# A change to a kernel

A Trainium2 kernel in Tile. Each change is traced through the code before it is run; then its result is given, and at the end why.

## The inputs

From the reference program:

~~~python
kernel_name = 'mk_adaln_d1_jaxref_r4_9b2dc8'
~~~

The reference program's inputs, by name, type and shape:

~~~text
L0_attn_x: float32 [4, 512, 512]
L0_attn_ln1_g: float32 [512]
L0_attn_ln1_b: float32 [512]
L0_attn_ln2_g: float32 [512]
L0_attn_ln2_b: float32 [512]
L0_attn_tm_decay: float32 [512]
L0_attn_tm_first: float32 [512]
L0_attn_tm_mk: float32 [1, 1, 512]
L0_attn_tm_mv: float32 [1, 1, 512]
L0_attn_tm_mr: float32 [1, 1, 512]
L0_attn_Wk: float32 [512, 512]
L0_attn_Wv: float32 [512, 512]
L0_attn_Wr: float32 [512, 512]
L0_attn_Wo: float32 [512, 512]
L0_attn_cm_mk: float32 [1, 1, 512]
L0_attn_cm_mr: float32 [1, 1, 512]
L0_attn_Wkey: float32 [2048, 512]
L0_attn_Wval: float32 [512, 2048]
L0_attn_Wcr: float32 [512, 512]
L0_ffn_Wsh_up: float32 [2, 512, 256]
L0_ffn_Wsh_down: float32 [2, 256, 512]
L0_ffn_Wrt_up: float32 [16, 512, 256]
L0_ffn_Wrt_down: float32 [16, 256, 512]
L0_ffn_W_router: float32 [512, 16]
L0_c: float32 [4, 512]
L0_wmod: float32 [512, 3072]
~~~

## The kernel

This version passes the check below. Parts that the changes do not touch are left out, as marked.

~~~python
from contextlib import ExitStack
import concourse.bass as bass
import concourse.tile as tile
from concourse import mybir
from concourse.masks import make_identity
from concourse._compat import with_exitstack
F32 = mybir.dt.float32
I32 = mybir.dt.int32
AF = mybir.ActivationFunctionType
ALU = mybir.AluOpType
AX = mybir.AxisListType
P = 128
B, T, H = 4, 512, 512
NT = T // P
NK = H // P
FF = 4 * H
NF = FF // P
NG = FF // H
D = 256
ND = D // P
E_SH, E_RT = 2, 16
# ... lines 22 to 34 stand in the diff
(SA, CA, GA, SB, CB, GB) = range(6)
@with_exitstack
def adaln_block(
    ctx: ExitStack,
    tc: tile.TileContext,
    x: bass.AP,
    c_t: bass.AP,
    w_mod: bass.AP,
    vecs: bass.AP,
    wk_t: bass.AP,
    wv_t: bass.AP,
    wr_t: bass.AP,
    wo_t: bass.AP,
    wkey_t: bass.AP,
    wval_t: bass.AP,
    wcr_t: bass.AP,
    sh_up: bass.AP,
    sh_down: bass.AP,
    rt_up: bass.AP,
    rt_down: bass.AP,
    w_router: bass.AP,
    out: bass.AP,
):
    tc_guard = tc.manual_schedule(engines={getattr(mybir.EngineType, e) for e in ("PE", "DVE", "Activation", "Pool", "SP")})
    ctx.enter_context(tc_guard)
    nc = tc.nc
    SMALL = dict(allow_small_or_imprecise_dtypes=True)
    const = ctx.enter_context(tc.tile_pool(name="const", bufs=1))
    wpool = ctx.enter_context(tc.tile_pool(name="w", bufs=8))
    tpool = ctx.enter_context(tc.tile_pool(name="t", bufs=N_ROW_TILES))
    stat = ctx.enter_context(tc.tile_pool(name="stat", bufs=8))
    dram = ctx.enter_context(tc.tile_pool(name="dram", bufs=1, space=bass.MemoryType.DRAM))
# ... lines 67 to 73 stand in the diff
    def load_w(src, name, parts=1):
        w = w_tile(name)
        n = NK // parts
        rows = src.rearrange("(k p) o -> p k o", p=P)
        for i in range(parts):
            nc.sync.dma_start(w[:, i * n : (i + 1) * n, :], rows[:, i * n : (i + 1) * n, :])
        return w
    def load_mod(i, parts=1):
        return load_w(w_mod[:, i * H : (i + 1) * H], f"wmod_{i}", parts)
    def load_x(b, t, name):
        xt = row_tile(name)
        nc.sync.dma_start(xt, x[b, t * P : (t + 1) * P, :])
        return xt
    cs = const.tile([P, NK, B], F32, tag="cs", name="cs")
    nc.sync.dma_start(cs, c_t)
    vec = const.tile([P, 10, NK], F32, tag="vec", name="vec")
# ... lines 90 to 96 left out
    ident = const.tile([P, P], F32, tag="ident", name="ident")
    make_identity(nc, ident)
    minus_half = const.tile([P, 1], F32, tag="mhalf", name="minus_half")
    nc.gpsimd.memset(minus_half, -0.5)
    ones = const.tile([P, H], F32, tag="ones", name="ones")
    nc.gpsimd.memset(ones, 1.0)
    cs_wide = const.tile([P, NK, 32], F32, tag="cs_wide", name="cs_wide")
    nc.gpsimd.memset(cs_wide, 0.0)
    csig = const.tile([P, NK, B], F32, tag="csig", name="csig")
# ... lines 106 to 108 left out
    warm = bank("ps_warm", "acc")
    for i in range(N_WARM):
        nc.tensor.matmul(warm, ident, ones, start=(i == 0), stop=(i == N_WARM - 1))
    mod_d = dram.tile([6, B, H], F32, tag="mod", name="mod_d")
    def mod_products(rows):
        ps = bank(f"ps_mod_{rows[0]}", "acc")
        for k in range(NK):
            for j, i in enumerate(rows):
                nc.tensor.matmul(
# ... lines 118 to 122 left out
                    tile_position=(0, 32 * j),
                )
        return ps
    def mod_rows(rows, ps):
        row = row_tile(f"row_{rows[0]}")
        n_gates = sum(i in (GA, GB) for i in rows)
        if n_gates:
            at = slice(0, 32 * n_gates)
# ... lines 131 to 134 left out
        for j, i in enumerate(rows):
            at = slice(32 * j, 32 * j + B)
# ... lines 137 to 141 left out
    def spread(i, b):
        t = row_tile(f"mod_{i}_{b}")
        nc.sync.dma_start(t, mod_d[i, b : b + 1, :].broadcast_to([P, H]))
        return t
    def spread_first(i):
        ps = bank(f"ps_first_{i}", "ps")
# ... lines 148 to 176 left out
        nc.scalar.activation(n, src, AF.Identity, scale=rstd, bias=nm)
        return n
    def turned(xn, k, name, tag):
        ps = bank(f"ps_t_{name}_{k}", tag)
# ... lines 181 to 185 left out
        nc.scalar.activation(hT, ps, AF.Identity, scale=vec[:, gain, k : k + 1], bias=vec[:, bias, k : k + 1])
# ... lines 187 to 189 left out
        nc.scalar.activation(t, hT, AF.Copy, scale=vec[:, m, k : k + 1])
# ... lines 191 to 209 left out
    def mix_steps(xn, gain, bias, mixes, out, name, tag):
        ps = turned(xn, 0, name, tag)
        late = []
        yield
        for k in range(NK):
            ready, late = late, []
# ... lines 216 to 227 left out
    def time_front(b):
        xt = x1s[b]
# ... lines 230 to 254 left out
        yield from mix_steps(xn, LN1_G, LN1_B, (MK, MV, MR), time_mixes[b], f"ln1_{b}", "acc")
    def channel_front(b, tag):
        xt = x1s[b]
        s, xn = {}, {}
        for half in (0, 2, 4):
# ... lines 260 to 298 left out
        nc.scalar.activation(e2, ps_k, AF.Relu, scale=-1.0, bias=over[:, 1, m : m + 1])
        nc.scalar.activation(e1, ps_k, AF.Relu, bias=over[:, 0, m : m + 1])
        nc.scalar.activation(e2, e2, AF.Exp, scale=-1.0)
        nc.scalar.activation(e1, e1, AF.Exp, scale=-1.0)
        nc.scalar.activation(e1, e1, AF.Copy, scale=0.0)
# ... lines 304 to 312 left out
        nc.scalar.activation(er, ps_r, AF.Exp, scale=-1.0)
# ... lines 314 to 320 left out
        ps = bank(f"ps_k_{b}_{m}")
# ... lines 322 to 327 left out
        ps = bank(f"ps_v_{b}_{m}", tag)
# ... lines 329 to 334 left out
        ps = bank(f"ps_r_{b}_{m}")
# ... lines 336 to 346 left out
    def time_first():
        b = 0
        rws[b] = []
        xt = x1s[b]
# ... lines 351 to 392 left out
        rows = (GA, GB, CB, SB)
        ps = mod_products(rows)
# ... lines 395 to 415 left out
    def load_keys(b, p):
        lo = wpool.tile([P, 4, H], F32, tag="w", name=f"keys_{b}_{p}_lo")
        hi = wpool.tile([P, 4, H], F32, tag="w", name=f"keys_{b}_{p}_hi")
        blocks = [lo[:, i, :] for i in range(4)] + [hi[:, i, :] for i in range(3)]
        keys[b, p] = [t.rearrange("p (k f) -> p k f", k=NK // 2) for t in blocks]
        if b == 0:
            for i, f, h in ((A11, 0, 0), (A12, 0, 1), (S3, 1, 0), (A22, 1, 1)):
                at = f * (FF // 2) + p * HT
                rows = wkey_t[h * HT : (h + 1) * HT, at : at + HT]
# ... lines 425 to 436 left out
    def keep_keys(p):
        lo, hi = loaded.pop(p)
# ... lines 439 to 443 left out
    def load_quarter(b, q):
# ... lines 445 to 447 left out
        else:
            i, j = divmod(q, 2)
            rows = wval_t[i * (FF // 2) : (i + 1) * (FF // 2), j * HT : (j + 1) * HT]
            nc.sync.dma_start(w, rows.rearrange("(k p) o -> p k o", p=P))
        return w
    def value_sums():
        def load(n):
            t = [row_tile(f"wsum_{n}_{q}", (P, 2, HT)) for q in range(4)]
            for q in range(4):
                i, j = divmod(q, 2)
                at = i * (FF // 2) + n * 2 * P
                rows = wval_t[at : at + 2 * P, j * HT : (j + 1) * HT]
                nc.sync.dma_start(t[q], rows.rearrange("(k p) o -> p k o", p=P))
            return t
        def store(n, t):
            at = slice(n * 2 * HT, (n + 1) * 2 * HT)
# ... lines 464 to 481 left out
    def front_and_sums():
        sums = value_sums()
        next(sums)
        for i, _ in enumerate(channel_front(0, "acc")):
# ... lines 486 to 488 left out
        drain(gate_terms(0))
        yield
        drain(sums)
# ... lines 492 to 498 left out
    def channel_mix(b):
# ... lines 500 to 529 left out
        def gate(i, j, v, out):
            nc.scalar.activation(out, v, AF.Sigmoid)
            both = out.rearrange("p (t o) -> p t o", t=2)
            row = ga[:, None, j * HT : (j + 1) * HT].broadcast_to([P, 2, HT])
# ... lines 534 to 538 left out
        X = bank(f"ps_gx_{b}", "acc")
        gate_product(X, left["A11"], gate_block(0, 0), True)
        g1 = copied("g1", X)
# ... lines 542 to 597 left out
        for p in range(N_PAIR):
            k = keys.pop((b, p))
            X = bank(f"ps_kx_{b}_{p}", "acc")
# ... lines 601 to 633 left out
        def product(q, acts, ps, fresh, done=None, mid=None):
            w = quarters.pop((b, q))
            for half in range(2):
# ... lines 637 to 652 left out
                if done is not None:
# ... lines 654 to 657 left out
        def result(i, j, part):
            sr = srs[i, j]
            nc.vector.tensor_mul(sr, sr, part)
# ... lines 661 to 663 left out
        X = bank(f"ps_x_{b}", "acc")
        get(2)
        yield from product(Q11, a11, X, True, minus(a11, a21, a11), late)
        c1 = copied("c1", X)
        Y = bank(f"ps_y_{b}", "acc")
        get(3)
        yield from product(T2, a11, Y, True)
        u2 = row_tile(f"u2_{b}")
        nc.vector.tensor_add(u2, c1, Y)
        Z = bank(f"ps_z_{b}", "acc")
# ... lines 674 to 678 left out
        yield from product(Q21, a12, X, False, minus(a12, a12, a11))
        result(0, 0, X)
        get(6)
        yield from product(T3, a21, Y, False)
        nc.vector.tensor_add(c5, c5, Y)
        result(1, 1, c5)
        if b + 1 < B:
            load_keys(b + 1, 0)
            gas[b + 1] = spread(GA, b + 1)
        yield from product(Q22, a12, Z, False)
        nc.vector.tensor_add(u2, u2, Z)
        result(0, 1, u2)
        yield from product(T4, a22, Y, False)
# ... lines 692 to 710 stand in the diff
    def table(name, n=NT):
        return stat.tile([P, n, E_RT], F32, tag=name, name=name, bufs=1)
    def channel_back(b):
        last = b == B - 1
        cb, sb = spread(CB, b), spread(SB, b)
        xt = x1s[b]
        s, xn = {}, {}
        def pause(n):
            for _ in range(n if last else 0):
                yield
        def m(t):
            xn[t] = row_tile(f"h3r_{b}_{t}")
            modulated(xn[t], xt[t], s[t], cb, sb)
# ... lines 724 to 726 left out
        def chunk(k, ps):
            h = row_tile(f"h3_{b}_{k}", (P, T))
            if last and k % 2:
                nc.vector.tensor_copy(h, ps)
            else:
                nc.scalar.activation(h, ps, AF.Copy)
            h3s[b].append(h)
        for t in range(NT):
            s[t] = statistics(xt[t], f"ln3_{b}_{t}")
# ... lines 736 to 743 left out
        if not last:
            yield
        if last:
            pss = [bank(f"ps_t_ln3_{b}_{k}", "acc") for k in range(NK)]
            for t in range(NT):
                for k in range(NK):
                    nc.tensor.transpose(pss[k][:, t * P : (t + 1) * P], xn[t][:, k * P : (k + 1) * P], ident)
# ... lines 751 to 755 left out
        else:
            for half in (0, 2):
                pss = [turned(xn, k, f"ln3_{b}", "ps") for k in (half, half + 1)]
# ... lines 759 to 762 left out
        ps = bank(f"ps_l_{b}")
# ... lines 764 to 775 left out
        wide = [P, NT, E_RT]
        tiles = slice(b * NT, (b + 1) * NT)
        def widened(t):
            return t[:, :, None].broadcast_to(wide)
        def each(t):
            return t[:, None, :].broadcast_to(wide)
        logits = table("logits")
        nc.vector.tensor_reduce(
            logits,
            ps_l.rearrange("p (t k e) -> p t k e", t=NT, k=NK)[:, :, :, :E_RT].rearrange("p t k e -> p t e k"),
            AX.X,
            ALU.add,
        )
        red, total, probs = small("red", NT), small("total", NT), table("probs")
        nc.vector.tensor_reduce(red, logits, AX.X, ALU.max)
        nc.vector.tensor_tensor(probs, logits, widened(red), ALU.subtract)
        nc.scalar.activation(probs, probs, AF.Exp)
        yield
        nc.vector.tensor_reduce(total, probs, AX.X, ALU.add)
        nc.vector.reciprocal(total, total)
        nc.vector.tensor_tensor(probs, probs, widened(total), ALU.mult)
        for i in range(TOP):
            top, pick = gates[:, i, tiles], picks[i][:, tiles, :]
            nc.vector.tensor_reduce(top, probs, AX.X, ALU.max)
            nc.vector.tensor_tensor(pick, probs, widened(top), ALU.is_equal)
            nc.vector.tensor_tensor(pick, pick, each(order), ALU.mult)
            rank = small("rank", NT)
            nc.vector.tensor_reduce(rank, pick, AX.X, ALU.max)
            nc.vector.tensor_tensor(pick, pick, widened(rank), ALU.is_equal)
            if i == 0:
                nc.vector.scalar_tensor_tensor(probs, pick, -2.0, probs, ALU.mult, ALU.add)
        both = table("both")
        nc.vector.tensor_add(both, picks[0][:, tiles, :], picks[1][:, tiles, :])
        yield
        yield from pause(1)
        ps_n = bank(f"ps_n_{b}")
        W = NT * E_RT
        for j, mat in enumerate((ones[:, :P], ahead)):
            nc.tensor.matmul(ps_n[:, j * W : (j + 1) * W], mat, both.rearrange("p t e -> p (t e)"), start=True, stop=True)
        yield
# ... lines 816 to 866 stand in the diff
            for t in range(NT):
                n = b * NT + t
                nc.vector.tensor_scalar(
                    at_row[i][:, t, :], ramp, row_of[:, i, t : t + 1], number[:, n : n + 1], ALU.is_equal, ALU.mult
                )
# ... lines 872 to 897 stand in the diff
                        stop=(i == TOP - 1 and t == NT - 1),
# ... lines 899 to 943 stand in the diff
        wd = w[:, NK * D :].rearrange("p (k h) -> p k h", k=ND)
        return wu, wd
    def load_shared(e):
        wu, wd = expert_tile(f"wsh_{e}")
        nc.sync.dma_start(wu, sh_up[e].rearrange("(k p) d -> p k d", p=P))
        nc.sync.dma_start(wd, sh_down[e].rearrange("(k p) h -> p k h", p=P))
        return wu, wd
    def shared_up(b, halves=False):
        mids[b] = []
        for wu, _ in shared:
            for m in range(ND):
                ps = bank(f"ps_up_sh_{b}_{len(mids[b])}")
                for k in range(NK):
                    nc.tensor.matmul(
                        ps, wu[:, k, m * P : (m + 1) * P], h3s[b][k], start=(k == 0), stop=(k == NK - 1)
                    )
                    if halves and k % 2:
                        yield
                act = row_tile(f"mid_{b}_{len(mids[b])}", (P, T))
                nc.scalar.activation(act, ps, AF.Gelu)
                mids[b].append(act)
                if not halves:
                    yield
        h3s[b] = None
    def down_products(b, t, ps, js):
        for j in js:
            nc.tensor.matmul(
                ps,
                mids[b][j][:, t * P : (t + 1) * P],
                shared[j // ND][1][:, j % ND, :],
# ... lines 974 to 976 left out
    def scaled_onto(b, t, part):
        add = row_tile(f"add_{b}_{t}")
        nc.vector.tensor_mul(add, part, gbs[b])
        nc.vector.tensor_add(x1s[b][t], x1s[b][t], add)
    def down_bank(b, t):
        return bank(f"ps_down_sh_{b}_{t}", "acc")
    def shared_down(b, halves=False):
        for t in range(NT):
            ps = down_bank(b, t)
            if halves:
                down_products(b, t, ps, (0, 1))
                yield
                down_products(b, t, ps, (2, 3))
                yield
            else:
                down_products(b, t, ps, range(4))
# ... lines 993 to 1015 stand in the diff
            nc.tensor.transpose(ps[:, k * P : (k + 1) * P], xg[:, k * P : (k + 1) * P], ident)
        xt = row_tile(f"xt_{s}", (P, NK, P))
        nc.vector.tensor_copy(xt.rearrange("p k t -> p (k t)"), ps)
        return s, xt, wu, wd
    def up(s, xt, wu, wd):
        ps = bank(f"ps_up_{s}")
        for k in range(NK):
            nc.tensor.matmul(ps[:, :D], xt[:, k, :], wu[:, k, :], start=(k == 0), stop=(k == NK - 1))
        act = row_tile(f"act_{s}", (P, D))
        nc.scalar.activation(act, ps[:, :D], AF.Gelu)
        return s, act, wd
    def turn_mid(s, act, wd):
        ps = bank(f"ps_at_{s}", "acc")
        for j in range(ND):
            nc.tensor.transpose(ps[:, j * P : (j + 1) * P], act[:, j * P : (j + 1) * P], ident)
        at = row_tile(f"at_{s}", (P, ND, P))
        nc.vector.tensor_copy(at.rearrange("p k t -> p (k t)"), ps[:, : ND * P])
        return s, at, wd
    def down(s, at, wd):
        ps = bank(f"ps_down_{s}", "acc")
        for j in range(ND):
            nc.tensor.matmul(ps, at[:, j, :], wd[:, j, :], start=(j == 0), stop=(j == ND - 1))
# ... lines 1038 to 1057 stand in the diff
        got[b, t] = []
        for c in range(TOP):
            y = row_tile(f"y_{c}_{n}")
# ... lines 1061 to 1080 stand in the diff
        nc.sync.dma_start(out[b, t * P : (t + 1) * P, :], x1s[b][t])
    def weave(main, back, plan=()):
        plan = iter(plan)
        for _ in main:
            for _ in range(next(plan, 1)):
                next(back, None)
    def drain(back):
        for _ in back:
            pass
    def chained(*parts):
        for p in parts:
            yield from p()
    inv = const.tile([P, 5, NK], F32, tag="inv", name="inv")
    nc.vector.tensor_scalar(inv, vec[:, MK : CR + 1, :], -1.0, 1.0, ALU.mult, ALU.add)
    over = const.tile([P, 2, NK], F32, tag="over", name="over")
    nc.vector.tensor_scalar(over[:, 0, :], vec[:, FIRST, :], -NEG, None, ALU.add)
    nc.vector.tensor_scalar(over[:, 1, :], vec[:, FIRST, :], -1.0, NEG, ALU.mult, ALU.add)
    first = time_first()
    next(first)
    order = const.tile([P, E_RT], F32, tag="order", name="order")
    nc.gpsimd.iota(order, pattern=[[-1, E_RT]], base=E_RT, channel_multiplier=0, **SMALL)
    ramp = const.tile([P, P], F32, tag="ramp", name="ramp")
    nc.gpsimd.iota(ramp, pattern=[[1, P]], base=0, channel_multiplier=0, **SMALL)
# ... lines 1104 to 1111 stand in the diff
    )
    square = [P, E_RT, E_RT]
    upto = const.tile(square, F32, tag="upto", name="upto")
    nc.gpsimd.affine_select(
        upto,
        ones[:, 0:1, None].broadcast_to(square),
        pattern=[[1, E_RT], [-1, E_RT]],
        base=0,
        channel_multiplier=0,
        compare_op=ALU.is_ge,
        fill=0.0,
    )
    router = const.tile([P, NK, 32], F32, tag="router", name="router")
    nc.gpsimd.memset(router, 0.0)
    back = time_front(1)
    for _ in range(4):
        next(back)
    weave(first, back, (1, 1, 1, 1, 0, 0, 0))
    drain(back)
    for b in range(1, B):
        if b + 1 < B:
            back = chained(lambda: time_front(b + 1))
        else:
# ... lines 1135 to 1137 left out
            gas[0] = spread(GA, 0)
        weave(time_mix(b), back, (2, 2, 1, 2) if b == 1 else ())
        drain(back)
    nc.sync.dma_start(router[:, :, :E_RT], w_router.rearrange("(k p) e -> p k e", p=P))
    for b in range(B):
        parts = []
        if b + 1 < B:
            parts.append(lambda: channel_front(b + 1, "ps"))
        if b >= 1:
            parts.append(lambda: channel_back(b - 1))
        if b + 1 < B:
            parts.append(lambda: gate_terms(b + 1))
        back = chained(*parts)
# ... lines 1151 to 1204 stand in the diff
        for j in range(4):
            nc.tensor.matmul(
                ps[:, :HT],
                mids[B - 1][j][:, (NT - 1) * P :],
                shared[j // ND][1][:, j % ND, at],
                start=(j == 0),
                stop=(j == 3),
            )
        add = row_tile(f"add_last_{at.start}", (P, HT))
        nc.vector.tensor_mul(add, ps[:, :HT], gbs[B - 1][:, at])
        nc.vector.tensor_add(last[:, at], last[:, at], add)
        nc.sync.dma_start(out[B - 1, (NT - 1) * P :, at], last[:, at])
_VECS = ["ln1_g", "ln1_b", "ln2_g", "ln2_b", "tm_first", "tm_mk", "tm_mv", "tm_mr", "cm_mk", "cm_mr"]
def kernel(**inputs):
# ... lines 1219 to 1225 left out
    laid = {
# ... lines 1227 to 1230 left out
        "wk_t": a["L0_attn_Wk"].T,
        "wv_t": a["L0_attn_Wv"].T,
        "wr_t": a["L0_attn_Wr"].T,
        "wo_t": a["L0_attn_Wo"].T,
        "wkey_t": a["L0_attn_Wkey"].T,
        "wval_t": a["L0_attn_Wval"].T,
        "wcr_t": a["L0_attn_Wcr"].T,
        "sh_up": a["L0_ffn_Wsh_up"],
        "sh_down": a["L0_ffn_Wsh_down"],
        "rt_up": a["L0_ffn_Wrt_up"],
        "rt_down": a["L0_ffn_Wrt_down"],
# ... lines 1242 to 1244 left out
    arrays, args = {}, []
    for name, v in laid.items():
# ... lines 1247 to 1249 left out
        args.append(nc.dram_tensor(f"in_{name}_dram", v.shape, dt, kind="ExternalInput").ap())
    args.append(nc.dram_tensor("out_0_dram", (B, T, H), F32, kind="ExternalOutput").ap())
# ... lines 1252 to 1255 left out
~~~

## The check

Each version is built for the chip and then run in the instruction-level simulator with its race detector on. The run must end, and the outputs must be finite and agree with the reference within bounds. A version can fail by a data race, a semaphore race, a deadlock, NaN or inf, wrong values, a read of memory that it has not written, or a refusal by the build. The simulator fills memory that was never written with NaN and refuses most reads of bytes that still belong to an earlier tile. Tile gives a tile its slot at its first write; tiles of one tag take their slots in the order in which the code first writes them, while other ready work may be reordered; a deadlock over slots is found when the kernel is built.

## Change 1, to the kernel above

~~~diff
--- before.py
+++ after.py
@@ -22,13 +22,16 @@
 TOP = 2
 N = B * T
 NTT = B * NT
-N_SLOT = (TOP * N - E_RT) // P + E_RT
-ROWS = N_SLOT * P
-N_FIRST = 41
-N_SURE = TOP * (B - 1) * T // P
+PAIR = 2 * P
+SURE = PAIR + 32
+N_SURE = 2 * E_RT + E_RT * 32 // P
+N_LIST = N_SURE + E_RT
+N_OVER = TOP * -(-(N - SURE) // P)
+ROWS = (N_SURE + 1) * P
 EPS = 1e-5
 N_ROW_TILES = 64
 N_WARM = 6
+N_OWN = 22
 AHEAD = 3
 NEG = -1e38
 (LN1_G, LN1_B, LN2_G, LN2_B, FIRST, MK, MV, MR, CK, CR) = range(10)
@@ -67,7 +70,13 @@
     psum = ctx.enter_context(tc.tile_pool(name="psum", bufs=4, space=bass.MemoryType.PSUM))
     def bank(name, tag="ps"):
         return psum.tile([P, 512], F32, tag=tag, name=name)
+    own = []
     def row_tile(name, shape=(P, H)):
+        if own:
+            t = own[0]
+            own.append(own.pop(0))
+            t = t[: shape[0], : shape[1] * (shape[2] if len(shape) > 2 else 1)]
+            return t.rearrange("p (a b) -> p a b", b=shape[2]) if len(shape) > 2 else t
         return tpool.tile(list(shape), F32, tag="t", name=name)
     def w_tile(name):
         return wpool.tile([P, NK, H], F32, tag="w", name=name)
@@ -692,19 +701,18 @@
         nc.vector.tensor_add(c1, c1, Y)
         result(1, 0, c1)
         channel_mixes[b] = None
-    def slots_by(b):
-        return (TOP * (b + 1) * T - E_RT) // P + E_RT
     gates = const.tile([P, TOP, NTT], F32, tag="gates", name="gates")
     picks = [const.tile([P, NTT, E_RT], F32, tag=f"pick_{i}", name=f"pick_{i}") for i in range(TOP)]
     sums = const.tile([P, NTT + 1, E_RT], F32, tag="sums", name="sums")
-    begun = const.tile([P, B + 1, E_RT], F32, tag="begun", name="begun")
-    base = const.tile([P, B + 1], F32, tag="base", name="base")
-    off_last = const.tile([P, E_RT], F32, tag="off_last", name="off_last")
+    places = const.tile([P, NTT, E_RT], F32, tag="places", name="places")
+    to_row = const.tile([P, 3, E_RT], F32, tag="to_row", name="to_row")
     pos_i = const.tile([P, TOP, NTT], I32, tag="pos_i", name="pos_i")
-    token_sum = const.tile([N_SLOT, P], F32, tag="token_sum", name="token_sum")
-    token = const.tile([P, N_SLOT], I32, tag="token", name="token")
-    behind = const.tile([1, N_SLOT], F32, tag="behind", name="behind")
-    expert = [const.tile([1, n], I32, tag=f"expert_{n}", name=f"expert_{n}") for n in (N_SURE, N_SLOT)]
+    token_sum = const.tile([N_LIST, P], F32, tag="token_sum", name="token_sum")
+    token = const.tile([P, N_LIST], I32, tag="token", name="token")
+    over_list = const.tile([P, E_RT], F32, tag="over_list", name="over_list")
+    over_token = const.tile([P, 1], I32, tag="over_token", name="over_token")
+    over_expert = const.tile([1, 1], I32, tag="over_expert", name="over_expert")
+    extra = const.tile([P, E_RT], F32, tag="extra", name="extra")
     used = const.tile([1, 1], I32, tag="used", name="used")
     def small(name, n, dtype=F32):
         return stat.tile([P, n], dtype, tag=name, name=name, bufs=1)
@@ -816,51 +824,38 @@
         for t in range(NT):
             n = b * NT + t
             nc.vector.tensor_add(sums[:, n + 1, :], sums[:, n, :], ps_n[:, t * E_RT : (t + 1) * E_RT])
-        place = table("place")
+        place = places[:, tiles, :]
         nc.vector.tensor_tensor(
             place, sums[:, tiles, :], ps_n[:, W:].rearrange("p (t e) -> p t e", e=E_RT)[:, :NT], ALU.add
         )
-        fill, fill_i = small("fill", E_RT), small("fill_i", E_RT, I32)
-        nc.vector.tensor_scalar(fill, sums[:, (b + 1) * NT, :], float(P - 1), None, ALU.add)
-        nc.vector.tensor_copy(fill_i, fill)
-        nc.vector.tensor_scalar(fill_i, fill_i, 7, None, ALU.arith_shift_right)
-        nc.vector.tensor_copy(begun[:, b + 1, :], fill_i)
-        new, ends, off = small("new", E_RT), small("ends", E_RT), small("off", E_RT)
-        nc.vector.tensor_sub(new, begun[:, b + 1, :], begun[:, b, :])
-        sq = row_tile(f"sq_{b}", (P, E_RT, E_RT))
-        nc.vector.tensor_tensor(sq, upto, new[:, None, :].broadcast_to([P, E_RT, E_RT]), ALU.mult)
-        nc.vector.tensor_reduce(ends, sq, AX.X, ALU.add)
-        nc.vector.scalar_tensor_tensor(off, ends, base[:, b : b + 1], begun[:, b + 1, :], ALU.add, ALU.subtract)
-        if b == 0:
-            nc.vector.scalar_tensor_tensor(place, each(off), float(P), place, ALU.mult, ALU.add)
-            nc.vector.tensor_copy(off_last, off)
-        else:
-            step, ge = small("step", E_RT), table("ge")
-            nc.vector.tensor_sub(step, off, off_last)
-            nc.vector.tensor_tensor(ge, place, each(begun_rows[b]), ALU.is_ge)
-            nc.vector.tensor_tensor(ge, ge, each(step), ALU.mult)
-            nc.vector.tensor_tensor(ge, ge, each(off_last), ALU.add)
-            nc.vector.scalar_tensor_tensor(place, ge, float(P), place, ALU.mult, ALU.add)
+        row, ge = table("row"), table("ge")
+        nc.vector.tensor_tensor(row, place, each(to_row[:, 0, :]), ALU.add)
+        for i, bound in ((1, PAIR), (2, SURE)):
+            nc.vector.scalar_tensor_tensor(ge, place, float(bound), each(to_row[:, i, :]), ALU.is_ge, ALU.mult)
+            nc.vector.tensor_tensor(row, row, ge, ALU.add)
+        nc.vector.tensor_scalar(ge, place, float(SURE + P), float(4 * N_LIST * P), ALU.is_ge, ALU.mult)
+        nc.vector.tensor_tensor(row, row, ge, ALU.add)
         if not last:
             yield
         pos = stat.tile([P, TOP, NT], F32, tag="pos", name=f"pos_{b}", bufs=1)
         for i in range(TOP):
-            nc.vector.tensor_tensor(probs, picks[i][:, tiles, :], place, ALU.mult)
+            nc.vector.tensor_tensor(probs, picks[i][:, tiles, :], row, ALU.mult)
             nc.vector.tensor_reduce(pos[:, i, :], probs, AX.X, ALU.add)
         part = stat.tile([P, TOP, NT], I32, tag="part", name=f"part_{b}", bufs=1)
         slot_of, row_of = (stat.tile([P, TOP, NT], F32, tag=n, name=f"{n}_{b}", bufs=1) for n in ("slot_of", "row_of"))
-        nc.vector.tensor_copy(pos_i[:, :, tiles], pos)
-        nc.vector.tensor_scalar(part, pos_i[:, :, tiles], 7, None, ALU.arith_shift_right)
+        whole = pos_i[:, :, tiles]
+        nc.vector.tensor_copy(whole, pos)
+        nc.vector.tensor_scalar(part, whole, 7, None, ALU.arith_shift_right)
         nc.vector.tensor_copy(slot_of, part)
-        nc.vector.tensor_scalar(part, pos_i[:, :, tiles], P - 1, None, ALU.bitwise_and)
+        nc.vector.tensor_scalar(part, whole, P - 1, None, ALU.bitwise_and)
         nc.vector.tensor_copy(row_of, part)
-        at_slot = row_tile(f"at_slot_{b}", (P, TOP, NT, N_SLOT))
+        at_slot = row_tile(f"at_slot_{b}", (P, TOP, NT, N_LIST))
         at_row = [row_tile(f"at_row_{b}_{i}", (P, NT, P)) for i in range(TOP)]
         for i in range(TOP):
-            shape = [P, NT, N_SLOT]
+            shape = [P, NT, N_LIST]
             nc.vector.tensor_tensor(
                 at_slot[:, i],
-                ramp[:, None, :N_SLOT].broadcast_to(shape),
+                ramp[:, None, :N_LIST].broadcast_to(shape),
                 slot_of[:, i, :, None].broadcast_to(shape),
                 ALU.is_equal,
             )
@@ -872,26 +867,27 @@
         yield
         if last:
             ps = bank(f"ps_rows_{b}")
-            nc.tensor.matmul(ps[:, :N_SLOT], token_sum, ident[:N_SLOT, :N_SLOT], start=True, stop=False)
+            nc.tensor.matmul(ps[:, :N_LIST], token_sum, ident[:N_LIST, :N_LIST], start=True, stop=False)
         yield from pause(3)
         if last:
             for i in range(TOP):
                 for t in range(NT):
                     nc.tensor.matmul(
-                        ps[:, :N_SLOT],
+                        ps[:, :N_LIST],
                         at_row[i][:, t, :],
                         at_slot[:, i, t, :],
                         start=False,
                         stop=(i == TOP - 1 and t == NT - 1),
                     )
-            nc.vector.tensor_copy(token, ps[:, :N_SLOT])
+            nc.vector.tensor_copy(token, ps[:, :N_LIST])
+            nc.vector.tensor_copy(over_list, ps[:, N_SURE:N_LIST])
             yield
         else:
             ps = bank(f"ps_rows_{b}")
             for i in range(TOP):
                 for t in range(NT):
                     nc.tensor.matmul(
-                        ps[:N_SLOT, :P],
+                        ps[:N_LIST, :P],
                         at_slot[:, i, t, :],
                         at_row[i][:, t, :],
                         start=(i == 0 and t == 0),
@@ -899,45 +895,34 @@
                     )
             yield
             if b == 0:
-                nc.vector.tensor_copy(token_sum, ps[:N_SLOT, :P])
+                nc.vector.tensor_copy(token_sum, ps[:N_LIST, :P])
             else:
-                nc.vector.tensor_add(token_sum, ps[:N_SLOT, :P], token_sum)
-        nc.vector.tensor_scalar(ends[0:1, :], ends[0:1, :], base[0:1, b : b + 1], None, ALU.add)
-        half = N_SLOT // 2 + 1
-        tab, count = row_tile(f"behind_{b}", (1, half, E_RT)), row_tile(f"count_{b}", (1, N_SLOT))
-        for lo in (0, half):
-            hi = min(lo + half, N_SLOT)
-            shape = [1, hi - lo, E_RT]
-            nc.vector.tensor_tensor(
-                tab[:, : hi - lo],
-                ends[0:1, None, :].broadcast_to(shape),
-                ramp[0:1, lo:hi, None].broadcast_to(shape),
-                ALU.is_le,
-            )
-            nc.vector.tensor_reduce((count if b else behind)[:, lo:hi], tab[:, : hi - lo], AX.X, ALU.add)
-        if b:
-            nc.vector.tensor_add(behind, behind, count)
-        if b >= B - 2:
-            e = expert[b - (B - 2)]
-            nc.vector.tensor_copy(e, behind[:, : e.shape[1]])
-            nc.vector.tensor_scalar(e, e, E_RT - 1, None, ALU.bitwise_and)
-        if last:
-            nc.vector.tensor_copy(used, ends[0:1, E_RT - 1 : E_RT])
-        else:
-            nc.vector.tensor_reduce(base[:, b + 1 : b + 2], begun[:, b + 1, :], AX.X, ALU.add)
-            begun_rows[b + 1] = const.tile([P, E_RT], F32, tag=f"begun_rows_{b + 1}", name=f"begun_rows_{b + 1}")
-            nc.vector.tensor_scalar(begun_rows[b + 1], begun[:, b + 1, :], float(P), None, ALU.mult)
-            if b:
-                nc.vector.scalar_tensor_tensor(step, new, 0.0, step, ALU.is_gt, ALU.mult)
-                nc.vector.tensor_add(off_last, off_last, step)
-        yield
-    begun_rows = {}
+                nc.vector.tensor_add(token_sum, ps[:N_LIST, :P], token_sum)
+        nc.vector.tensor_scalar(row_of, row_of, float(N_SURE * P), None, ALU.add)
+        nc.vector.tensor_tensor(pos, pos, row_of, ALU.min)
+        nc.vector.tensor_copy(whole, pos)
+        yield
+    def over_tables():
+        cnt, first, hot = small("cnt", E_RT), small("first", 1), small("hot", E_RT)
+        cnt_i = small("cnt_i", E_RT, I32)
+        nc.vector.tensor_scalar(cnt, sums[:, NTT, :], -float(SURE), 0.0, ALU.add, ALU.max)
+        nc.vector.scalar_tensor_tensor(hot, cnt, 0.0, order, ALU.is_gt, ALU.mult)
+        nc.vector.tensor_reduce(first, hot, AX.X, ALU.max)
+        nc.vector.tensor_tensor(hot, hot, first.broadcast_to([P, E_RT]), ALU.is_equal)
+        nc.vector.tensor_tensor(hot, hot, over_list, ALU.mult)
+        nc.vector.tensor_scalar(first, first, -1.0, float(E_RT), ALU.mult, ALU.add)
+        nc.vector.tensor_scalar(first, first, float(E_RT - 1), None, ALU.min)
+        nc.vector.tensor_copy(over_expert, first[0:1, :])
+        nc.vector.tensor_reduce(first, hot, AX.X, ALU.add)
+        nc.vector.tensor_copy(over_token, first)
+        nc.vector.tensor_scalar(cnt, cnt, float(P - 1), None, ALU.add)
+        nc.vector.tensor_copy(cnt_i, cnt)
+        nc.vector.tensor_scalar(cnt_i, cnt_i, 7, None, ALU.arith_shift_right)
+        nc.vector.tensor_copy(extra, cnt_i)
+        nc.vector.tensor_reduce(first, extra, AX.X, ALU.add)
+        nc.vector.tensor_copy(used, first[0:1, :])
     y_d = dram.tile([ROWS, H], F32, tag="y_d", name="y_d")
-    def clear_rest():
-        zero = row_tile("zero")
-        nc.gpsimd.memset(zero, 0.0)
-        for s in range(N_FIRST, N_SLOT):
-            nc.sync.dma_start(y_d[s * P : (s + 1) * P, :], zero)
+    over_d = dram.tile([N_OVER * P, H], F32, tag="over_d", name="over_d")
     def expert_tile(name):
         w = wpool.tile([P, NK * D + ND * H], F32, tag="w", name=name)
         wu = w[:, : NK * D].rearrange("p (k d) -> p k d", k=NK)
@@ -993,23 +978,97 @@
             scaled_onto(b, t, ps)
             if not halves:
                 yield
-    def fetch_weights(s):
-        e = nc.sync.value_load(expert[s >= N_SURE][0:1, s : s + 1], min_val=0, max_val=E_RT - 1)
+    def load_expert(e):
+        wu, wd = expert_tile(f"wrt_{e}")
+        nc.sync.dma_start(wu, rt_up[e].rearrange("(k p) d -> p k d", p=P))
+        nc.sync.dma_start(wd, rt_down[e].rearrange("(k p) h -> p k h", p=P))
+        return wu, wd
+    def fetch_weights(s, expert):
+        e = nc.sync.value_load(expert, min_val=0, max_val=E_RT - 1)
         wu, wd = expert_tile(f"wrt_{s}")
         nc.sync.dma_start(wu, rt_up[bass.ds(e, 1)].rearrange("o (k p) d -> p (o k) d", p=P))
         nc.sync.dma_start(wd, rt_down[bass.ds(e, 1)].rearrange("o (k p) h -> p (o k) h", p=P))
         return wu, wd
-    def fetch_rows(s):
+    def fetch_rows(s, tokens):
         xg = row_tile(f"xg_{s}")
         nc.gpsimd.indirect_dma_start(
             out=xg,
             out_offset=None,
             in_=h3_d,
-            in_offset=bass.IndirectOffsetOnAxis(ap=token[:, s : s + 1], axis=0),
+            in_offset=bass.IndirectOffsetOnAxis(ap=tokens, axis=0),
         )
         return xg
-    def fetch(s):
-        return (fetch_rows(s), *fetch_weights(s))
+    rows, wrt = {}, {}
+    xts, acts, xt_rest, act_rest = {}, {}, {}, {}
+    def fetch_pair(e):
+        for q in range(2):
+            rows[e, q] = fetch_rows(2 * e + q, token[:, 2 * e + q : 2 * e + q + 1])
+        if e % 4 == 0:
+            s = 2 * E_RT + e // 4
+            rows[e // 4] = fetch_rows(s, token[:, s : s + 1])
+    def turn_rest(g):
+        xg = rows.pop(g)
+        ps = bank(f"ps_xr_{g}")
+        for k in range(NK):
+            nc.tensor.transpose(ps[:, k * P : (k + 1) * P], xg[:, k * P : (k + 1) * P], ident)
+        xt_rest[g] = row_tile(f"xr_{g}", (P, NK, P))
+        nc.vector.tensor_copy(xt_rest[g].rearrange("p k t -> p (k t)"), ps)
+        act_rest[g] = row_tile(f"ar_{g}", (P, ND, 4, 32))
+    def turn_pair(e):
+        xg = [rows.pop((e, q)) for q in range(2)]
+        pss = [bank(f"ps_xt_{e}_{h}") for h in range(2)]
+        xts[e] = [row_tile(f"xt_{e}_{k}", (P, SURE)) for k in range(NK)]
+        for k in range(NK):
+            at = pss[k // 2][:, (k % 2) * PAIR : (k % 2 + 1) * PAIR]
+            for q in range(2):
+                nc.tensor.transpose(at[:, q * P : (q + 1) * P], xg[q][:, k * P : (k + 1) * P], ident)
+            nc.vector.tensor_copy(xts[e][k][:, :PAIR], at)
+        if e % 4 == 0:
+            turn_rest(e // 4)
+        for k in range(NK):
+            nc.vector.tensor_copy(xts[e][k][:, PAIR:], xt_rest[e // 4][:, k, (e % 4) * 32 : (e % 4 + 1) * 32])
+    def up_pair(e):
+        xt = xts.pop(e)
+        acts[e] = row_tile(f"ap_{e}", (P, ND, PAIR))
+        for m in range(ND):
+            ps = bank(f"ps_up_{e}_{m}")
+            for k in range(NK):
+                nc.tensor.matmul(
+                    ps[:, :SURE], wrt[e][0][:, k, m * P : (m + 1) * P], xt[k], start=(k == 0), stop=(k == NK - 1)
+                )
+            nc.scalar.activation(acts[e][:, m, :], ps[:, :PAIR], AF.Gelu)
+            nc.scalar.activation(act_rest[e // 4][:, m, e % 4, :], ps[:, PAIR:SURE], AF.Gelu)
+    def down_pair(e):
+        act = acts.pop(e)
+        for q in range(2):
+            ps = bank(f"ps_down_{e}_{q}", "acc")
+            for m in range(ND):
+                nc.tensor.matmul(
+                    ps, act[:, m, q * P : (q + 1) * P], wrt[e][1][:, m, :], start=(m == 0), stop=(m == ND - 1)
+                )
+            y = row_tile(f"y_{e}_{q}")
+            if q:
+                nc.vector.tensor_copy(y, ps)
+            else:
+                nc.scalar.activation(y, ps, AF.Copy)
+            keep(2 * e + q, y)
+        if e % 4 == 3:
+            down_rest(e // 4)
+    def down_rest(g):
+        ps = bank(f"ps_down_r_{g}", "acc")
+        for m in range(ND):
+            for j in range(4):
+                nc.tensor.matmul(
+                    ps[32 * j : 32 * (j + 1), :],
+                    act_rest[g][:, m, j, :],
+                    wrt[4 * g + j][1][:, m, :],
+                    start=(m == 0),
+                    stop=(m == ND - 1),
+                    tile_position=(0, 32 * j),
+                )
+        y = row_tile(f"y_r_{g}")
+        nc.scalar.activation(y, ps, AF.Copy)
+        keep(2 * E_RT + g, y)
     def turn(s, xg, wu, wd):
         ps = bank(f"ps_xt_{s}")
         for k in range(NK):
@@ -1038,20 +1097,101 @@
         y = row_tile(f"y_{s}")
         nc.scalar.activation(y, ps, AF.Copy)
         return s, y
-    def keep(s, y):
-        nc.sync.dma_start(y_d[s * P : (s + 1) * P, :], y)
-    def slots(lo, hi, ready=None):
-        steps = [turn, up, turn_mid, down, keep]
+    def keep(s, y, into=y_d):
+        nc.sync.dma_start(into[s * P : (s + 1) * P, :], y)
+    def general():
+        own.extend([row_tile(f"own_{i}") for i in range(N_OWN)])
+        sq, ends, off = row_tile("sq", (P, E_RT, E_RT)), small("ends", E_RT), small("off", E_RT)
+        nc.vector.tensor_tensor(sq, upto, extra[:, None, :].broadcast_to([P, E_RT, E_RT]), ALU.mult)
+        nc.vector.tensor_reduce(ends, sq, AX.X, ALU.add)
+        nc.vector.tensor_sub(off, ends, extra)
+        nc.vector.tensor_scalar(off, off, float(P), -float(SURE), ALU.mult, ALU.add)
+        wide = [P, NTT, E_RT]
+        there, work = row_tile("there", wide), row_tile("work", wide)
+        nc.vector.tensor_tensor(there, places, off[:, None, :].broadcast_to(wide), ALU.add)
+        at = const.tile([P, TOP, NTT], I32, tag="over_at", name="over_at")
+        over_gates = const.tile([P, TOP, NTT], F32, tag="over_gates", name="over_gates")
+        ps = bank("ps_over")
+        token_g = const.tile([P, N_OVER], I32, tag="token_g", name="token_g")
+        for i in range(TOP):
+            v = row_tile(f"v_{i}", (P, 3, NTT))
+            over, place, slot = (v[:, n, :] for n in range(3))
+            whole = row_tile(f"whole_{i}", (P, 2, NTT)).bitcast(I32)
+            nc.vector.tensor_tensor(work, picks[i], places, ALU.mult)
+            nc.vector.tensor_reduce(over, work, AX.X, ALU.add)
+            nc.vector.tensor_scalar(over, over, float(SURE), None, ALU.is_ge)
+            nc.vector.tensor_tensor(work, picks[i], there, ALU.mult)
+            nc.vector.tensor_reduce(place, work, AX.X, ALU.add)
+            nc.vector.tensor_tensor(place, place, over, ALU.mult)
+            nc.vector.tensor_copy(at[:, i, :], place)
+            nc.vector.tensor_tensor(over_gates[:, i, :], gates[:, i, :], over, ALU.mult)
+            nc.vector.tensor_tensor(gates[:, i, :], gates[:, i, :], over_gates[:, i, :], ALU.subtract)
+            nc.vector.tensor_copy(whole[:, 0, :], place)
+            nc.vector.tensor_scalar(whole[:, 1, :], whole[:, 0, :], 7, None, ALU.arith_shift_right)
+            nc.vector.tensor_copy(slot, whole[:, 1, :])
+            nc.vector.tensor_scalar(whole[:, 1, :], whole[:, 0, :], P - 1, None, ALU.bitwise_and)
+            nc.vector.tensor_copy(place, whole[:, 1, :])
+            nc.vector.tensor_scalar(slot, slot, 1.0, None, ALU.add)
+            nc.vector.tensor_tensor(slot, slot, over, ALU.mult)
+            nc.vector.tensor_scalar(slot, slot, -1.0, None, ALU.add)
+            shape = [P, NTT, N_OVER]
+            at_slot = row_tile(f"over_slot_{i}", shape)
+            nc.vector.tensor_tensor(
+                at_slot,
+                ramp[:, None, :N_OVER].broadcast_to(shape),
+                slot[:, :, None].broadcast_to(shape),
+                ALU.is_equal,
+            )
+            for n in range(NTT):
+                if n % NT == 0:
+                    at_row = row_tile(f"over_row_{i}_{n}", (P, NT, P))
+                nc.vector.tensor_scalar(
+                    at_row[:, n % NT, :], ramp, place[:, n : n + 1], number[:, n : n + 1], ALU.is_equal, ALU.mult
+                )
+                nc.tensor.matmul(
+                    ps[:, :N_OVER],
+                    at_row[:, n % NT, :],
+                    at_slot[:, n, :],
+                    start=(i == 0 and n == 0),
+                    stop=(i == TOP - 1 and n == NTT - 1),
+                )
+        nc.vector.tensor_copy(token_g, ps[:, :N_OVER])
+        shape = [1, N_OVER, E_RT]
+        tab, behind = row_tile("tab", shape), row_tile("behind", (1, N_OVER))
+        expert = const.tile([1, N_OVER], I32, tag="expert", name="expert")
+        nc.vector.tensor_tensor(
+            tab, ends[0:1, None, :].broadcast_to(shape), ramp[0:1, :N_OVER, None].broadcast_to(shape), ALU.is_le
+        )
+        nc.vector.tensor_reduce(behind, tab, AX.X, ALU.add)
+        nc.vector.tensor_scalar(behind, behind, float(E_RT - 1), None, ALU.min)
+        nc.vector.tensor_copy(expert, behind)
+        def fetch(s):
+            name = N_SURE + 1 + s
+            return s, fetch_rows(name, token_g[:, s : s + 1]), *fetch_weights(name, expert[0:1, s : s + 1])
+        steps = [turn, up, turn_mid, down, lambda s, y: keep(s, y, over_d)]
         flight = [None] * len(steps)
-        ready = ready or [fetch(s) for s in range(lo, lo + AHEAD)]
-        for s in range(lo, hi + len(steps) - 1):
-            args = (s, *ready.pop(0)) if s < hi else None
+        ready = [fetch(s) for s in range(AHEAD)]
+        for s in range(N_OVER + len(steps) - 1):
+            args = ready.pop(0) if s < N_OVER else None
             for i, step in enumerate(steps):
                 done = step(*args) if args is not None else None
                 args, flight[i] = flight[i], done
-            if s + AHEAD < hi:
+            if s + AHEAD < N_OVER:
                 ready.append(fetch(s + AHEAD))
-            yield s
+        for b in range(B):
+            for t in range(NT):
+                for i in range(TOP):
+                    n = b * NT + t
+                    y = row_tile(f"over_y_{i}_{n}")
+                    nc.gpsimd.indirect_dma_start(
+                        out=y,
+                        out_offset=None,
+                        in_=over_d,
+                        in_offset=bass.IndirectOffsetOnAxis(ap=at[:, i, n : n + 1], axis=0),
+                    )
+                    nc.vector.tensor_scalar(y, y, over_gates[:, i, n : n + 1], None, ALU.mult)
+                    scaled_onto(b, t, y)
+        own.clear()
     got = {}
     def gather(b, t):
         n = b * NT + t
@@ -1061,20 +1201,23 @@
             nc.gpsimd.indirect_dma_start(
                 out=y,
                 out_offset=None,
-                in_=y_d[: slots_by(b) * P, :],
+                in_=y_d,
                 in_offset=bass.IndirectOffsetOnAxis(ap=pos_i[:, c, n : n + 1], axis=0),
             )
             got[b, t].append(y)
     def gates_of(b, t):
         n = b * NT + t
         return [gates[:, c, n : n + 1] for c in range(TOP)]
-    def routed(b, t, engine=None):
+    def routed_and(b, t, ps):
         g0, g1 = gates_of(b, t)
         y0, y1 = got.pop((b, t))
-        if engine is nc.vector:
-            nc.vector.tensor_scalar(y1, y1, g1, None, ALU.mult)
-        else:
-            nc.scalar.activation(y1, y1, AF.Copy, scale=g1)
+        nc.vector.scalar_tensor_tensor(y0, y0, g0, ps, ALU.mult, ALU.add)
+        nc.vector.scalar_tensor_tensor(y0, y1, g1, y0, ALU.mult, ALU.add)
+        scaled_onto(b, t, y0)
+    def routed(b, t):
+        g0, g1 = gates_of(b, t)
+        y0, y1 = got.pop((b, t))
+        nc.scalar.activation(y1, y1, AF.Copy, scale=g1)
         nc.vector.scalar_tensor_tensor(y0, y0, g0, y1, ALU.mult, ALU.add)
         scaled_onto(b, t, y0)
     def store_out(b, t):
@@ -1104,8 +1247,10 @@
     number = const.tile([P, NTT], F32, tag="number", name="number")
     nc.gpsimd.iota(number, pattern=[[P, NTT]], base=0, channel_multiplier=1, **SMALL)
     nc.gpsimd.memset(sums[:, 0, :], 0.0)
-    nc.gpsimd.memset(begun[:, 0, :], 0.0)
-    nc.gpsimd.memset(base[:, 0:1], 0.0)
+    for i, (step, start) in enumerate(
+        ((PAIR, 0), (32 - PAIR, 2 * E_RT * P - PAIR), (P - 32, (N_SURE - 2 * E_RT) * P - 32))
+    ):
+        nc.gpsimd.iota(to_row[:, i, :], pattern=[[step, E_RT]], base=start, channel_multiplier=0, **SMALL)
     ahead = const.tile([P, P], F32, tag="ahead", name="ahead")
     nc.gpsimd.affine_select(
         ahead, ones[:, :P], pattern=[[1, P]], base=0, channel_multiplier=-1, compare_op=ALU.is_gt, fill=0.0
@@ -1151,54 +1296,73 @@
         plan = {0: [1] * 3 + [0] * 16, B - 1: [1] * 4 + [0, 0, 1] * 4}
         weave(channel_mix(b), back, plan.get(b, ()))
         drain(back)
-        if b == 0:
-            clear_rest()
     shared = [load_shared(e) for e in range(E_SH)]
-    gbs = [spread(GB, b) for b in range(B)]
+    gbs = [spread(GB, b) for b in range(1)]
     mids = [None] * B
-    weights = [fetch_weights(s) for s in range(AHEAD)]
+    wrt = {e: load_expert(e) for e in range(6)}
     cover = [(shared_up, 0), (shared_up, 1), (shared_down, 0)]
     back = channel_back(B - 1)
     weave(chained(*[lambda f=f, b=b: f(b, True) for f, b in cover]), back)
     drain(back)
-    ready = [(fetch_rows(s), *weights[s]) for s in range(AHEAD)]
-    groups = chained(lambda: shared_down(1), lambda: shared_up(2))
-    last_ups = shared_up(B - 1)
-    at = [slots_by(b) + 5 for b in range(B - 1)]
-    for s in slots(0, N_FIRST, ready):
-        if s >= slots_by(0) - 1 and (s - slots_by(0)) % 2:
-            next(groups, None)
-        for b in range(B - 2):
-            if 0 <= s - at[b] < NT:
-                gather(b, s - at[b])
-            if 0 <= s - at[b] - 2 < NT:
-                routed(b, s - at[b] - 2)
-            if 0 <= s - at[b] - 3 < NT:
-                store_out(b, s - at[b] - 3)
-        if s >= slots_by(B - 2) + 4:
-            for t in range(2):
-                gather(B - 2, 2 * (s - slots_by(B - 2) - 4) + t)
-        if s >= N_FIRST:
+    for e in range(2):
+        fetch_pair(e)
+    between, last_ups = shared_up(2), shared_up(3)
+    turn_pair(0)
+    next(between)
+    for e in range(E_RT):
+        if e + 2 < E_RT:
+            fetch_pair(e + 2)
+        if e + 1 < E_RT:
+            turn_pair(e + 1)
+        else:
+            single = turn(N_SURE, fetch_rows(N_SURE, over_token), *over_weights)
+        up_pair(e)
+        if e == 1:
+            over_tables()
+        next(between, None)
+        if e:
+            down_pair(e - 1)
+        if e % 4 == 0 and e:
+            for n in range(e + 2, min(e + 6, E_RT)):
+                wrt[n] = load_expert(n)
+            if e + 6 > E_RT:
+                over_weights = fetch_weights(N_SURE, over_expert)
+                gbs += [spread(GB, b) for b in range(1, B)]
+    single = up(*single)
+    next(last_ups)
+    down_pair(E_RT - 1)
+    single = turn_mid(*single)
+    next(last_ups)
+    keep(*down(*single))
+    n_used = nc.values_load(used[0:1, 0:1], min_val=0, max_val=N_OVER)
+    with tc.If(n_used > 1):
+        general()
+    tiles = [(b, t) for b in range(B) for t in range(NT)]
+    for bt in tiles[:4]:
+        gather(*bt)
+    ahead_of = iter(tiles[4:])
+    for t in range(NT):
+        if t < 2:
             next(last_ups)
-    drain(groups)
-    drain(last_ups)
-    for t in range(NT // 2):
-        routed(B - 2, t, nc.vector)
-    n_used = nc.values_load(used[0:1, 0:1], min_val=0, max_val=N_SLOT)
-    with tc.If(n_used > N_FIRST):
-        drain(slots(N_FIRST, N_SLOT))
-    for t in range(NT):
-        gather(B - 1, t)
-    rest = [(B - 2, t) for t in range(NT // 2, NT)] + [(B - 1, t) for t in range(NT)]
-    routed(*rest.pop(0))
-    for n in range(2 * NT - 1):
-        b, t = B - 2 + n // NT, n % NT
+        if t:
+            routed(0, t - 1)
+            store_out(0, t - 1)
+            gather(*next(ahead_of))
+    for n in range(3 * NT - 1):
+        b, t = 1 + n // NT, n % NT
         ps = down_bank(b, t)
         down_products(b, t, ps, range(4))
-        scaled_onto(b, t, ps)
+        if n == 0:
+            routed(0, NT - 1)
+            store_out(0, NT - 1)
+            gather(*next(ahead_of))
+        routed_and(b, t, ps)
         store_out(b, t)
-        if rest:
-            routed(*rest.pop(0))
+        for bt in ahead_of:
+            gather(*bt)
+            break
+        if n == 3 * NT - 3:
+            routed(B - 1, NT - 1)
     last = x1s[B - 1][NT - 1]
     for at in (slice(0, HT), slice(HT, H)):
         ps = bank(f"ps_last_{at.start}", "acc")
~~~

### Trace

1. The diff, in order.
 - Constants: PAIR=256, SURE=288, N_SURE=32+4=36, N_LIST=52, N_OVER=2·ceil(1760/128)=28, ROWS=37·128=4736.
 - `row_tile` may serve from `own`, a list of tiles with tag "t".
 - Const tiles: `places`, `to_row`, `over_*` and `extra` replace `begun`, `base`, `off_last`, `behind` and `expert`.
 - `channel_back`: row arithmetic, lists of width 52, and a clip of `pos_i` at the end. `over_tables` is added; `clear_rest` is removed.
 - Expert loop: `fetch_pair`, `turn_pair`, `up_pair`, `down_pair` and `down_rest`, on banks "ps" and "acc" with pool "w".
 - `general()` sits under `tc.If(n_used > 1)`; the gathers read all of `y_d`; `routed_and` reads PSUM.
 - The iotas fill `to_row`; the tail has a new order.

2. Do the row formulas agree with the slots? `to_row` 0 gives 256e, so row = place+256e. For place>=256 the second adds -224e+3840, giving (place-256)+32e+4096, which is slot 32+e//4. For place>=288 the third adds 96e+480, giving (place-288)+128e+4608, which is slot 36+e. At 416 and above, 26624=208·128 is added, so `is_equal` against `ramp[:52]` never matches. At e=15, place 287 gives 31+480+4096=4607, the last row of slot 35. The regions are disjoint.

3. Can a gather index leave `y_d`? `pos` is lowered to `row_of`+4608, at most 4735, while sure rows stay below 4608. ROWS is 4736, so it is in bounds. `whole` is first read for `part`, then rewritten; `gather` reads `pos_i` only at the tail.

4. Who writes every row of `y_d` now that `clear_rest` is gone? `down_pair(e)` keeps 2e and 2e+1, slots 0 to 31. `down_rest(g)` keeps 32 to 35. `keep(*down(*single))` writes slot 36 through the default `into=y_d`. All 37 blocks are written before the first `gather`, and Tile orders them through the DRAM tile.

5. Token lists. For b<3, `ps[:52,:P]` is summed into `token_sum`. For b=3 it enters `ps[:, :52]` through `ident[:52,:52]` with start=True, and the later products use start=False. Empty places give token 0, a valid row. `at_slot` has 2·4·52=416 columns, within the 512 of tag "t". `over_list` copies columns 36:52 of the same bank after the stop.

6. `over_tables` at e==1: is the no-overflow case sound? All `hot` are 0 and `first`=0, so the equality is 1 everywhere, and times an all-zero list it gives token 0. The expert is 16, limited to 15. With one overflowing expert e, `order` is 16-e, so `first` recovers e and its list. With more than 128 over, or several experts over, `used`>1 and `general` runs. `over_expert` is read by `value_load` at e=12, after its write.

7. Weight slots, eight of "w", each 2048 floats. Two shared plus experts 0 to 5 make 8. In trip 4, `down_pair(3)` and `down_rest(0)` finish using 0 to 3, then 6 to 9 load. Trip 8 loads 10 to 13 after the last use of 4 to 7. Trip 12 loads 14, 15 and `over_weights` after the last use of 8 to 11. In trip 15 `single` finds `over_weights` set. Each wanted slot has its last reader earlier in the code, so no cycle forms.

8. Row slots, 64. In trip 2, roughly: x1s 16, h3s[2] and h3s[3] 8, mids[1] and mids[2] 8, gbs 1, gathered rows 5, xts 8, rest tiles 2, acts 2, y and spare 4: about 54. At the `If`: x1s 16, gbs 4, mids 4+4+2, h3s[3] 4, own 22: 56. Both fit. Lines left out may hold a few more; none printed shows an excess.

9. PSUM. `turn_pair` needs two "ps" banks and `turn_rest` a third, of four. Each 288-column product fits 512. DVE copies one half of a bank while TensorE goes on to the other; Tile serializes same-bank accesses of two engines. In `down_rest`, four column tiles write partitions 32j to 32j+31 with start at m==0. The Trainium skill on PSUM says first_mm clears the bank only on the quadrants written, so j=1's start does not harm j=0's sum.

10. Data of the pair loop. `xts[e][k][:, :256]` comes from the transposes and 256:288 from `xt_rest`; at e=0, `turn_rest(0)` comes first, and rows[0] is filled at fetch e=0. `act_rest[g]` gets m 0..1 and j 0..3 by e=4g+3, before `down_rest(g)`. After the loop `down_pair(15)` covers g=3.

11. `general`. Do 22 own tiles wrap over live data? Setup takes 19: sq, there, work, then 7 for each i, tab and behind; nothing still needed is overtaken. The pipeline takes 5 per trip and `xg` is read 3 trips after its fetch, with 10 draws between, under 22. The largest shapes are 512 columns; (P,16,28) and (1,28,16) are 448. For two experts 28 slots are needed; for three, (3232+381)/128 floors to 28. `over_d` is written for all 28 slots, and non-over indices are 0. The gates of over tokens drop to zero, so slot 36 counts once at most. The `bitcast` on a rearranged view is a builder call whose rules are not printed.

12. Tail order. Gathers: 4 up front, 3 in the t loop, then index 7 at n=0, then one per n, so all 16 are done by n=7. Tile 4 is used at n=0 and was gathered at t=1. `routed(3,3)` runs at n=9 and finds tile 15. `last_ups` gets 2+2 nexts, so mids[3] has 4 entries before n=8. `gbs` 1 to 3 are spread in trip 12. (0,t) had `shared_down(0)` in the cover, and (3,3) gets its shared part in the final halves.

13. Operands. `routed_and` has one PSUM tensor input on VectorE, which is legal; y0 and y1 are SBUF from partition 0. The iota and memset on GpSimd write SBUF. DMAs touch no PSUM. The Gelu reads of 0:256 and 256:288 follow the stop of their group.

14. Space: const tiles gain about 1.9 KiB and lose about 1.1 KiB; stat stays nearly level. Growth is under 1 KiB, and the whole total cannot be formed because pool lines are left out.

15. Weighing: no step reached a fault. The riskiest new access is the unrestricted gather from `y_d`, closed by `nc.vector.tensor_tensor(pos, pos, row_of, ALU.min)` together with the keep of slot 36. What remains is a builder refusal of a view in `general`, or tight slots in unseen lines. The forecast is a pass.

Verdict before the run: it passes the check (chance of passing: 82 in 100).

### Result

The version deadlocked.

~~~text
DeadlockException: Deadlock detected!
Tile wrt_37_5997 (needed by I-5845, BassTileConditionalBlock from kernel.py::1338) is waiting for a slot of tag 'w' of pool 'w' (bufs=8); only 2 of that tag's slots are held (by wsh_0_4398, wsh_1_4401), but this control-flow block can't start until as many are free as its body uses.
If the tiles on a line above must be live at the same time, raise bufs= for their tag or give some of them another tag.
  line 1416, in kernel: with _tile.TileContext(nc) as tc:
~~~

## Trying a fix

The message names `wrt_37`, the first weight tile of `general()`: `fetch` passes `N_SURE + 1 + s`, 37 at s=0. Tag 'w' has 8 slots, and the conditional block waits until all those its body uses are free. `wsh_0` and `wsh_1` hold 2 and cannot be released before it, because `down_products` reads `shared` in the tail. Only 6 can be free. Before the change the body ran `slots(N_FIRST, N_SLOT)`, 47-41=6 tiles; `for s in range(N_OVER + len(steps) - 1)` now draws 28, which take all 8 slots. `own` bounds only tag "t". A repair can bound the body's weight tiles at 6 and keep the shared pair. Fetching s+6 follows `down` of s in one trip, so a ring of six suffices, without touching SBUF size or prefetch depth.

~~~diff
--- before.py
+++ after.py
@@ -33,4 +33,5 @@
 N_WARM = 6
 N_OWN = 22
+N_OWN_W = 6
 AHEAD = 3
 NEG = -1e38
@@ -984,7 +985,12 @@
         nc.sync.dma_start(wd, rt_down[e].rearrange("(k p) h -> p k h", p=P))
         return wu, wd
+    own_w = []
     def fetch_weights(s, expert):
         e = nc.sync.value_load(expert, min_val=0, max_val=E_RT - 1)
-        wu, wd = expert_tile(f"wrt_{s}")
+        if own_w:
+            wu, wd = own_w.pop(0)
+            own_w.append((wu, wd))
+        else:
+            wu, wd = expert_tile(f"wrt_{s}")
         nc.sync.dma_start(wu, rt_up[bass.ds(e, 1)].rearrange("o (k p) d -> p (o k) d", p=P))
         nc.sync.dma_start(wd, rt_down[bass.ds(e, 1)].rearrange("o (k p) h -> p (o k) h", p=P))
@@ -1102,4 +1108,5 @@
     def general():
         own.extend([row_tile(f"own_{i}") for i in range(N_OWN)])
+        own_w.extend([expert_tile(f"own_w_{i}") for i in range(N_OWN_W)])
         sq, ends, off = row_tile("sq", (P, E_RT, E_RT)), small("ends", E_RT), small("off", E_RT)
         nc.vector.tensor_tensor(sq, upto, extra[:, None, :].broadcast_to([P, E_RT, E_RT]), ALU.mult)
@@ -1193,4 +1200,5 @@
                     scaled_onto(b, t, y)
         own.clear()
+        own_w.clear()
     got = {}
     def gather(b, t):
~~~

The body now has six 'w' tiles, which fit beside `wsh_0` and `wsh_1`. Each rewrite waits for the last products that read those bytes, at the latest the `down` issued earlier in the trip, so the ring adds no cycle. Tag "t" needs 22 beside about 34 held, and no PSUM bank crosses the block. The build's trace had already reached the end of the kernel, so the calls that make the views passed. What remains is a fault in numbers, or one that this deadlock hid. A pass is likely. Chance of passing: 80 in 100.

The patched version passed the check.

The run confirms that six weight tiles in the block fit beside the two shared ones; the patched version was not run on a chip. The patch cures the fault: a tile's next load waits for the products that last read its bytes, at the latest the `down`, and `AHEAD` stays 3. It gives up no part of the change. The pass does not show that the inputs made `n_used > 1`, so the arithmetic of `general()` may be untested.

## Why change 1 failed

The deciding rule is in the message: the block cannot start until as many slots are free as its body uses. In program order only 6 weight tiles are live at once, slots s-3 to s+2 while slot s-3 is in `down`, and those would have fitted. The patched version keeps that live peak and passes, so the wait goes by the tiles that the body uses, not by how many are live together. Before the change the body also stood under an `If`, but its slots 41 to 46 allocated exactly as many weight tiles as were free.

On a chip. The build stops while the instructions are being ordered, so no program exists and nothing reaches a chip.

The trace in hindsight. Step 7 went wrong. It counted the "w" slots only for the two shared experts, the routed experts and `over_weights`, then concluded "so no cycle forms". Step 8 counted tag "t" at the `If`, and step 11 checked the rotation of `own`, but both left "w" out.

The printed code pointed the other way. `own.extend([row_tile(f"own_{i}") for i in range(N_OWN)])` gives row tiles a fixed stock inside the block, while `expert_tile` had none. The figure of 56 row slots in step 8 recounts as 34 outside plus 22 own, and the 19 setup draws in step 11 also stand. Step 15 named as remaining risks a view refusal in `general` and tight slots in unseen lines. The patched version builds with the same views, and the shortage of "w" slots follows from printed lines.

To carry over. When a change enlarges the body of a Tile `If`, count for every pool tag all tiles the body uses, not only those live together, take at most the tag's `bufs`, and compare that with the slots left by tiles that are held across the block and that the body does not use. A body that allocates more tiles than the tag has slots still builds when no slot of that tag is held across it and its tiles live together fit those slots: `general()` takes far more than four banks of tag "ps" and passes, because all four are free there and few are live together.
